# A change to a kernel

A Trainium2 kernel in raw Bass for eight cores. Each change is traced through the code before it is run; then its result is given, and at the end why.

## The inputs

From the reference program:

~~~python
kernel_name = 'mk_xattn_seq_d4_seqx_r8_9e0278'
~~~

The reference program's inputs, by name, type and shape, before any split over the cores:

~~~text
x: float32 [4, 512, 128]
ctx_1024: float32 [4, 154, 128]
L0_xattn_w_qkv: float32 [128, 384]
L0_xattn_b_qkv: float32 [384]
L0_xattn_w_ckv: float32 [128, 256]
L0_xattn_b_ckv: float32 [256]
L0_xattn_g1: float32 [128]
L0_xattn_be1: float32 [128]
L0_xattn_g2: float32 [128]
L0_xattn_be2: float32 [128]
L0_xattn_gf: float32 [128]
L0_xattn_bf: float32 [128]
L0_xattn_w1: float32 [128, 512]
L0_xattn_b1: float32 [512]
L0_xattn_w2: float32 [512, 128]
L0_xattn_b2: float32 [128]
L1_xattn_Wq1: float32 [128, 128]
L1_xattn_Wkv1: float32 [128, 256]
L1_xattn_Wo1: float32 [128, 128]
L1_xattn_bo1: float32 [128]
L1_xattn_Wq2: float32 [128, 128]
L1_xattn_Wkv2: float32 [128, 256]
L1_xattn_Wo2: float32 [128, 128]
L1_xattn_bo2: float32 [128]
L1_xattn_Wff1: float32 [128, 1024]
L1_xattn_bff1: float32 [1024]
L1_xattn_Wff2: float32 [512, 128]
L1_xattn_bff2: float32 [128]
L1_xattn_ln1_s: float32 [128]
L1_xattn_ln1_b: float32 [128]
L1_xattn_ln2_s: float32 [128]
L1_xattn_ln2_b: float32 [128]
L1_xattn_ln3_s: float32 [128]
L1_xattn_ln3_b: float32 [128]
L2_xattn_wq_m: float32 [128, 128]
L2_xattn_bq_m: float32 [128]
L2_xattn_wk_m: float32 [128, 128]
L2_xattn_bk_m: float32 [128]
L2_xattn_wv_m: float32 [128, 128]
L2_xattn_bv_m: float32 [128]
L2_xattn_g_m: float32 [128]
L2_xattn_b_m: float32 [128]
L2_xattn_wq_c: float32 [128, 128]
L2_xattn_bq_c: float32 [128]
L2_xattn_wk_c: float32 [128, 128]
L2_xattn_bk_c: float32 [128]
L2_xattn_wv_c: float32 [128, 128]
L2_xattn_bv_c: float32 [128]
L2_xattn_g_c: float32 [128]
L2_xattn_b_c: float32 [128]
L2_xattn_f0_w: float32 [128, 128]
L2_xattn_f0_b: float32 [128]
L2_xattn_f1_w: float32 [128, 128]
L2_xattn_f1_b: float32 [128]
L2_xattn_g_d: float32 [128]
L2_xattn_b_d: float32 [128]
L3_xattn_Wq: float32 [128, 128]
L3_xattn_Wk: float32 [128, 128]
L3_xattn_Wv: float32 [128, 128]
~~~

## The kernel

This version passes the check below. Parts that the changes do not touch are left out, as marked.

~~~python
from contextlib import ExitStack
import concourse.bass as bass
from concourse import mybir
F32 = mybir.dt.float32
BF16 = mybir.dt.bfloat16
ALU = mybir.AluOpType
ACT = mybir.ActivationFunctionType
AX = mybir.AxisListType
CORES = 8
P = 128
B, T, D = 4, 512, 128
SHARE = CORES // B
HALVES = 2
HT = T // HALVES
TPH = HT // P
NT = T // P
OT = T // SHARE // P
S = 154
SB = S - P
KB = 32
H, DH = 16, 8
PAIRS = H // 2
GROUPS = H // 4
TERMS = 6
KR = TERMS * DH
# ... lines 26 to 29 left out
ONES = 1.0019378662109375
FC = 4
EPS = 1e-5
# ... lines 33 to 39 stand in the diff
STACKED = 16 * 2
SLOTS = 6
OPERANDS = ([("k", a, h) for a in (CAUSAL, SELF) for h in range(HALVES)]
            + [("q", a, h) for a in (CAUSAL, SELF, CROSS) for h in range(HALVES)] + [("kc", l) for l in range(2)])
RAW_LEFT = [OPERANDS.index(key) for key in (("k", CAUSAL, 0), ("q", CAUSAL, 0), ("kc", 0))]
# ... lines 45 to 74 left out
SET_COLUMNS = [sum(n for _, n in s) for s in WEIGHT_SETS]
WEIGHT_AT = {}
for _set, _names in enumerate(WEIGHT_SETS):
    _at = 0
    for _name, _n in _names:
# ... lines 80 to 91 stand in the diff
        return [(j, t, "both") for j in range(4) for t in range(TPH)]
# ... lines 93 to 104 stand in the diff
        return 0
    return max(0, kt - TPH * hf) * P
def diagonal(c, kt):
    a, hf, _ = round_of(c)
    return a == CAUSAL and kt not in ("A", "B") and kt >= TPH * hf
ENGINES = ("PE", "ACT", "DVE", "POOL", "SP")
SLACK = 0.15
MODE_SWITCH = 0.1
TABLE_LOAD = 1.28
FILLER = 0.11
# ... lines 115 to 121 stand in the diff
def small_tiles(job):
    return job[0] in ("PV", "nm", "vc", "sel") or job[0] == "ST" and job[2] == "B"
AHEAD = {
}
# ... lines 126 to 132 stand in the diff
SEM_HOP = 0.07
PE_LATENCY = 0.15
DMA_TIME = 2.8
def plan():
    jobs = {}
    def mm(n, count=1, fp32=True):
        return ("PE", count * (0.005 + n / (592 if fp32 else 2390)))
    def act(n, count=1, columns=0):
        return ("ACT", count * (0.14 + 0.095 * columns + n / 1215))
    def dve(n, count=1):
        return ("DVE", count * (0.1 + n / 960))
# ... lines 144 to 147 left out
    def add(job, bank, stages, deps, lag=0.0):
        merged = []
        for engine, cost in stages:
            if merged and merged[-1][0] == engine:
                cost += merged.pop()[1]
            merged.append((engine, cost))
        jobs[job] = (bank, merged, [d for d in deps if d], lag)
    def norm(k, t, src, affine=True):
# ... lines 156 to 186 left out
    for key, time, after in ((("k", CAUSAL, 1), 0.9, ("sel", "kc", 0, 0)), (("k", SELF, 0), 0.9, ("nm", 0)), (("kc", 1), 0.6, ("nm", 0))):
# ... lines 188 to 193 left out
    for hf in range(HALVES):
# ... lines 195 to 201 left out
        for what in "qk":
            split((what, CAUSAL, hf), HT, turned + [("load", "w0")])
        add(("v", CAUSAL, hf), "R", [mm(P, 2), dve(HT)], turned + [("load", "bc0"), ("v_ones",),
                                                                   None if hf else ("sel", "k", CAUSAL, 0, 0)])
    add(("ctxT",), "R", [mm(P, 1.05), act(S)], [("load", "ctx")])
    split(("kc", 0), S, [("ctxT",), ("load", "w1"), ("col",)])
    add(("vc", 0), "R", [mm(D, 5), dve(P, 5)], [("ctxT",), ("load", "w1"), ("load", "bc0"), ("v_ones",),
                                                ("sel", "kc", 0, 0)])
# ... lines 210 to 216 stand in the diff
            norm(2, t, ("hat", 1, t), False)
            add(("bias", "b2", t), None, [pool(P)], [("hat", 2, t)])
            add(("turn", 2, t), "R", [mm(P, 0.55), act(P, 1, 2)], [("hat", 2, t)])
            add(("hid", t), "R", [mm(FC * P, 1, False), mm(P, 4), act(FC * P)], [("turn", 2, t), ("split",)])
            add(("ffn", 0, t), "R", [mm(D, 4), dve(P)], [("hid", t), ("bias", "b2", t)])
# ... lines 222 to 225 left out
        split(("k", SELF, hf), HT, turned)
# ... lines 227 to 242 left out
            add(("gate", t), "AB", [mm(2 * P, 2, False), mm(P, 4), act(2 * P, 2), dve(2 * P, 2), dve_sb(FC * P), ("DVE", SEM_HOP)],
                [("turn", 5, t), ("lin", t)])
# ... lines 245 to 283 left out
    steps = [(c, kt) for c in range(ROUNDS) for kt in key_tiles(c)]
    for c in range(ROUNDS):
        a, hf, g = round_of(c)
# ... lines 287 to 289 left out
        if a == CAUSAL:
            ready.append(("mask",))
            ready += [there("k", a, h) for h in range(hf + 1)] + [there("kc", 0)]
        elif a == CROSS:
            ready += [there("kc", 1)]
        units = []
        for u in max_units(c):
            key = ("S", c, *u)
# ... lines 298 to 308 stand in the diff
            n = HT - first_query(c, kt)
            columns = n if kt == "B" else 4 * n
            add(("ST", c, kt), "AB", [mm(n, 1 if kt == "B" else 4, False), act(columns)], [("nm", c), before,
                ("PV", *steps[steps.index((c, kt)) - SLOTS]) if steps.index((c, kt)) >= SLOTS else None])
            before = ("ST", c, kt)
            if diagonal(c, kt):
# ... lines 315 to 325 stand in the diff
            followers[d].append(j)
    rank = {}
    def way(j):
        if (j, 0) not in rank:
            _, stages, _, lag = jobs[j]
            rest = lag + max((way(f) for f in followers[j]), default=0.0)
            for i in reversed(range(len(stages))):
                rest += stages[i][1] + SEM_HOP
# ... lines 334 to 343 left out
    for job in jobs:
# ... lines 345 to 347 left out
    waiting = {j: len(set(d)) for j, (_, _, d, _) in jobs.items()}
    ready = {(j, 0): 0.0 for j in jobs if not waiting[j]}
    tiled, table = False, "exp"
    while ready:
# ... lines 352 to 365 left out
                               - STAY * (o[1] == "PE" and small_tiles(o[2]) != tiled)
# ... lines 367 to 381 left out
        order[e].append(j)
        now = clock[e] + SEM_HOP + (PE_LATENCY if e == "PE" else 0.0)
        if e == "PE" and bank:
# ... lines 385 to 388 left out
            continue
        done[j] = now + lag
        if j[0] == "acc":
# ... lines 392 to 398 stand in the diff
    assert len(done) == len(jobs), "jobs that wait for one another"
    return {e: order[e] for e in ENGINES}, banks, done, busy, fillers
def four_cross_attention_blocks(nc: bass.Bass, out: bass.AP, x_in, ctx_in, mask_in, rows_in, bc_in, weights_in):
    ORDER, BANK_OF, _, _, FILLERS = plan()
    nth = {}
    for engine in ENGINES:
        seen = {}
        for job in ORDER[engine]:
            seen[job[0]] = seen.get(job[0], 0) + 1
            nth[(engine, job)] = seen[job[0]]
    with ExitStack() as ctx:
        def sb(name, shape, dt=F32):
            return ctx.enter_context(nc.sbuf_tensor(name, shape, dt))
        def sem(name):
            return ctx.enter_context(nc.semaphore(name))
        x = sb("x", [P, NT, D])
        tm = sb("tm", [P, NT, D])
# ... lines 416 to 439 left out
        v_self = sb("v_self", [P, 2, NT, H, DH + 1])
        vc_a = sb("vc_a", [P, 2, H, DH + 1])
        vc_b = sb("vc_b", [P, 2, GROUPS, DH + 1])
        E = sb("E", [P, SLOTS, 4, HT])
        raw = sb("raw", [P, 12, HT])
        parts = sb("parts", [P, 12, 3, HT], BF16)
        hid0 = sb("hid0", [P, HALVES, FC, HT])
# ... lines 447 to 453 stand in the diff
        ve = sb("ve", [P, NT])
# ... lines 455 to 461 stand in the diff
        vd = sb("vd", [P, NT, D])
        qd = sb("qd", [P, OT * P])
        kx = {a: sb("kx_" + a, [P, S]) for a in "cd"}
# ... lines 465 to 468 left out
        late = sb("late", [P, 2, OT * T])
        probs = late[:, 0].rearrange("p (t k) -> p t k", t=OT)
        probs_t = late[:, 1].rearrange("p (t k n) -> p t k n", t=OT, k=NT)
# ... lines 472 to 499 left out
        def half(buf, hf):
# ... lines 501 to 518 left out
        x_loaded = [sem(f"x_loaded{i}") for i in range(HALVES)]
# ... lines 520 to 539 left out
        op_no = {key: i for i, key in enumerate(OPERANDS)}
# ... lines 541 to 545 left out
        max_joined = sem("max_joined")
        nm_step = sem("nm_step")
        nm_ready = sem("nm_ready")
# ... lines 549 to 554 stand in the diff
        var_eps = sem("var_eps")
        rstd_ready = sem("rstd_ready")
        scaled = sem("scaled")
# ... lines 558 to 569 left out
        for job in ORDER["PE"]:
# ... lines 571 to 578 left out
        def await_bank(eng, key):
            u, n = turn[key]
            eng.wait_ge(filled[u], n)
            return bank(u)
        def fills(key):
            return filled[turn[key][0]]
        def frees(key):
            return freed[turn[key][0]]
        def await_taken(eng, key):
            u, n = turn[key]
            eng.wait_ge(freed[u], n)
        def await_hat(eng, k, t):
            eng.wait_ge(hat_ready, nth[("DVE", ("hat", k, t))])
        def await_biased(eng, key, t):
            eng.wait_ge(x_biased, nth[("POOL", ("bias", key, t))])
# ... lines 594 to 607 left out
        def await_slot(eng, c, kt):
# ... lines 609 to 612 left out
            if k == key_tiles(r)[-1]:
                await_bank(eng, ("acc", r))
# ... lines 615 to 633 left out
        def pe_turn(pe, job):
            _, k, t = job
            if k in (0, 2, 3, 4, 5, 8, 9, 10):
# ... lines 637 to 643 stand in the diff
            ps = claim(pe, job)
            pe.transpose(ps[:, 0:P], src[:, t, :], ident[:, :]).then_inc(fills(job), 1)
        def pe_project(pe, job):
            what, a, hf = job
            k, *at = PROJ[a]
            name, o = at["qkv".index(what)]
# ... lines 650 to 690 left out
        def pe_scores_for_max(pe, job):
            _, c, j, i, what = job
            a, hf, g = round_of(c)
            h = 4 * g + j
            q = q_stack[0:STACK, HALVES * a + hf, h, :]
            k = k_stack[0:STACK, min(a, 1), h // 2, :]
            await_operand(pe, ("q", a, hf), g)
            if a != CROSS and what != "ctx":
                for b in ([i] if what == "half" else range(hf + 1) if a == CAUSAL else range(HALVES)):
# ... lines 700 to 705 stand in the diff
            ps = claim(pe, job)
            if what == "ctx":
                for t in range(TPH):
                    mm = pe.matmul(ps[:, t * S:(t + 1) * S], q[:, t * P:(t + 1) * P], kc,
                                   start=True, stop=True)
            elif what == "half":
                for t in range(TPH):
# ... lines 713 to 723 left out
        def pe_turn_max(pe, job):
            c = job[1]
            pe.wait_ge(nm_ready, nth[("POOL", job)])
# ... lines 727 to 735 left out
        def pe_shifted_scores(pe, job):
# ... lines 737 to 739 left out
            await_taken(pe, ("nm", c))
            ps = claim(pe, job)
            q0 = first_query(c, kt)
            for j in range(4):
# ... lines 744 to 749 left out
                k = kc_stack[0:STACK, l, h // 2, 0:P] if kt == "A" else k_stack[0:STACK, a, h // 2, kt * P:(kt + 1) * P]
                mm = pe.matmul(ps[:, j * HT:j * HT + HT - q0], k, q, start=True, stop=True)
            mm.then_inc(fills(job), 1)
        def pe_weighted_values(pe, job):
            _, c, kt = job
            a, hf, g = round_of(c)
            l = min(a, 1)
            e = slot(c, kt)
            first, last = kt == key_tiles(c)[0], kt == key_tiles(c)[-1]
# ... lines 759 to 765 stand in the diff
            await_taken(pe, ("ST", c, kt))
            if diagonal(c, kt):
                pe.wait_ge(cut_done, nth[("DVE", ("cut", c, kt))])
            ps = bank("ACC")
            q0 = first_query(c, kt)
            for j in range(4):
                h = 4 * g + j
                o = ps[KB * j:KB * j + DH + 1, q0:HT]
                if kt == "B":
# ... lines 775 to 805 left out
        def pe_ffn_out(pe, job):
            _, l, t = job
            w = pe_weight(pe, "L1_xattn_Wff2" if l else "L0_xattn_w2")
            if l:
                pe.wait_ge(hidden_ready, nth[("DVE", ("gate", t))])
            else:
                await_taken(pe, ("hid", t))
# ... lines 813 to 817 left out
        def pe_token_major(pe, job, src, w):
            pe.matmul(claim(pe, job)[:, 0:D], src, w, start=True, stop=True).then_inc(fills(job), 1)
        def pe_feature_major(pe, job, w, src):
            ps = claim(pe, job)
            pe.matmul(ps[:, 0:src.shape[-1]], w, src, start=True, stop=True).then_inc(fills(job), 1)
# ... lines 823 to 841 left out
        def pe_turn_probs(pe, job):
            _, a, t = job
            await_taken(pe, ("Sd", a, t))
# ... lines 845 to 866 left out
        def pe_job(pe, job):
# ... lines 868 to 914 left out
            elif what == "wo":
                _, a, t = job
                w = pe_weight(pe, "L1_xattn_Wo1" if a == SELF else "L1_xattn_Wo2")
                await_taken(pe, ("turn", 11 if a == SELF else 12, t))
# ... lines 919 to 969 left out
            elif what == "h2":
# ... lines 971 to 975 left out
                await_taken(pe, ("h1", t))
# ... lines 977 to 986 left out
        TABLE_AFTER = {("pt", "c"): ACT.Gelu, ("h2",): ACT.Exp}
        free_columns = iter(range(12))
        def act_fetch_for_next(act, job):
            if job[0:-1] in TABLE_AFTER and all(ORDER["ACT"].index(job) >= ORDER["ACT"].index((*job[0:-1], t))
                                                for t in range(OT)):
                act_fetch(act, TABLE_AFTER[job[0:-1]])
        def act_fetch(act, function):
# ... lines 994 to 1000 stand in the diff
            last, following = max(i for i in users if i <= at), next((i for i in users if i > at), None)
            if following is None or any(j[0:2] == ("turn", 2) for j in ORDER["ACT"][last:at]):
                return None
            had, needs = (TABLES[ORDER["ACT"][i][0]] for i in (last, following))
            return needs if needs != had else None
        def act_turn(act, job):
            _, k, t = job
            ps = await_bank(act, job)[:, 0:P]
# ... lines 1009 to 1015 left out
            r.then_inc(frees(job), 1)
            if k == 2 and table_to_fetch(job) == ACT.Gelu:
                act_fetch(act, ACT.Gelu)
        def act_lead(act, job, scale, bias):
            o = op_no[job]
            m = S if job[0] == "kc" else HT
            ps = await_bank(act, job)[:, 0:m]
            if job[0:2] == ("q", CAUSAL):
                act.activation(raw[:, o, 0:m], ps, IDN, bias=bias, scale=scale)
            act.activation(parts[:, o, 0, 0:m], ps, IDN, bias=bias, scale=scale).then_inc(lead_ready[o], 1)
        def act_job(act, job):
            what = job[0]
            if what == "col":
                ps = await_bank(act, job)
                b = at_col["L0_xattn_b_qkv"]
                act.mul(colx[:, 0:1], ps[:, b:b + 1], HEAD_SCALE[CAUSAL]).then_inc(q_bias_ready, 1)
                act.copy(col[:, :], ps[:, 0:ALL_ROWS]).then_inc(frees(job), 1)
            elif what == "ctxT":
                ps = await_bank(act, job)
                act.copy(ctx_t[:, :], ps[:, 0:S]).then_inc(frees(job), 1)
# ... lines 1036 to 1047 left out
            elif what == "sel":
                key, g = job[1:-1], job[-1]
                ps = await_bank(act, job)[0:STACK]
# ... lines 1051 to 1058 left out
                i.then_inc(frees(job), 1)
            elif what == "mid":
                o = op_no[job[1:]]
                m = S if job[1] == "kc" else HT
                await_taken(act, job[1:])
                act.copy(parts[:, o, 1, 0:m], raw[:, o, 0:m]).then_inc(mid_ready[o], 1)
# ... lines 1065 to 1070 stand in the diff
                i.then_inc(frees(job), 1)
            elif what == "ST":
                _, c, kt = job
                ps = await_bank(act, job)
                await_slot(act, c, kt)
                e = slot(c, kt)
                if kt == "B":
                    r = act.activation(e[:, 0, :], ps[:, 0:HT], ACT.Exp)
                else:
# ... lines 1080 to 1085 stand in the diff
                if c >= 2:
                    await_bank(act, ("out", c - 2))
                act.copy(acc_s[:, c % 2, :], ps[:, 0:HT]).then_inc(frees(job), 1)
                await_taken(act, job)
                act.sem_inc(acc_copied, 1)
            elif what == "hid":
                t = job[1]
                ps = await_bank(act, job).rearrange("p (m t) -> p m t", m=FC)
                act.activation(hidden(t), ps, ACT.Gelu).then_inc(frees(job), 1)
                if table_to_fetch(job) == ACT.Exp:
                    act_fetch(act, ACT.Exp)
            elif what == "lin":
                t = job[1]
                of_slot = [j[1] for j in ORDER["ACT"] if j[0] == "lin" and j[1] % 2 == t % 2]
                if of_slot.index(t) > 0:
                    act.wait_ge(hidden_ready, nth[("DVE", ("gate", of_slot[of_slot.index(t) - 1]))])
                ps = await_bank(act, job).rearrange("p (m t) -> p m t", m=FC)
                act.mul(lin_s[:, t % 2], ps, 0.5).then_inc(frees(job), 1)
            elif what == "gate":
                t = job[1]
                act.wait_ge(gate_half, nth[("PE", job)])
                ps = bank(turn[job][0])
                for i in range(2):
                    if i:
                        await_bank(act, job)
                    act.activation(gate_half_of(hidden(t), i), gate_bank(ps, i), ACT.Tanh, scale=0.851)\
                       .then_inc(tanh_ready, 1)
            elif what == "kd":
                ps = await_bank(act, job)
                act.activation(kd[:, tile_cols(job[1])], ps[:, 0:P], IDN, bias=colv("L2_xattn_bk_m")).then_inc(frees(job), 1)
            elif what == "qd":
                ps = await_bank(act, job)
                act.wait_ge(colx_ready, COLX)
                act.activation(qd[:, own(job[2])], ps[:, 0:P], IDN, bias=colx[:, 1:2], scale=0.125).then_inc(frees(job), 1)
            elif what == "wqT":
                ps = await_bank(act, job)
                act.wait_ge(parts_ready[RAW_LEFT[0]], 1)
                act.copy(wq_t[job[1]], ps[:, 0:P]).then_inc(frees(job), 1)
            elif what == "kw":
                ps = await_bank(act, job)
                act.wait_ge(parts_ready[RAW_LEFT[1 + "cd".index(job[1])]], 1)
                act.mul(kw[job[1]], ps[:, 0:S], 0.125 if job[1] == "c" else float(D) ** -0.5).then_inc(frees(job), 1)
            elif what == "kx":
                a = job[1]
                ps = await_bank(act, job)
                act.activation(kx[a][:, :], ps[:, 0:S], IDN,
                               bias=colv("L2_xattn_bk_c") if a == "c" else 0.0).then_inc(frees(job), 1)
            elif what == "Sd":
                _, a, t = job
                act.wait_ge(dmaxed, nth[("DVE", job)])
                ps = await_bank(act, job)
                act.activation(probs[:, t, 0:KEYS[a]], ps[:, 0:KEYS[a]], ACT.Exp,
                               bias=nmx[:, t:t + 1], accum_out=rsum[:, t:t + 1]).then_inc(frees(job), 1)
            elif what == "pt":
                _, a, t = job
                ps = await_bank(act, job).rearrange("p (k n) -> p k n", k=NT)
# ... lines 1142 to 1146 left out
                r.then_inc(frees(job), 1)
            elif what == "h1":
                ps = await_bank(act, job)
                act.activation(qd[:, own(job[1])], ps[:, 0:P], ACT.Gelu, bias=colv("L2_xattn_f0_b"))\
                   .then_inc(frees(job), 1)
            elif what == "h2":
                ps = await_bank(act, job)
                act.activation(to[:, job[1], :], ps[:, 0:D], ACT.Gelu).then_inc(frees(job), 1)
# ... lines 1155 to 1164 left out
        def norm_src(k, t):
            return (to if k >= 6 else xb if k == 2 else x)[:, t, :]
# ... lines 1167 to 1169 left out
        def dve_moments(dve, job):
            _, k, t = job
            src = norm_src(k, t)
            if k == 0:
                dve.wait_ge(x_loaded[t // TPH], 16)
            elif k == 1:
                dve.wait_ge(x_attended, nth[("DVE", ("att", t))])
# ... lines 1177 to 1180 left out
            elif k in (4, 5):
                await_taken(dve, ("wo", SELF if k == 4 else CROSS, t))
            elif k in (6, 8):
                await_taken(dve, ("pv", "m" if k == 6 else "c", t))
            else:
                await_taken(dve, ("h2", t))
                dve.tensor_tensor(to[:, t, :], to[:, t, :], xo[:, t, :], ALU.add).then_inc(h2_added, 1)
                dve.wait_ge(h2_added, sum(j[0:2] == ("mom", 10) for j in ORDER["DVE"][0:ORDER["DVE"].index(job) + 1]))
            dve.bn_stats(st[:, t, :], src).then_inc(stats_done, 1)
            dve.wait_ge(stats_done, nth[("DVE", job)])
            dve.bn_aggr(mv[:, t, :], st[:, t, :]).then_inc(moments, 1)
            dve.wait_ge(moments, nth[("DVE", job)])
            dve.tensor_scalar(ve[:, t:t + 1], mv[:, t, 1:2], EPS, None, ALU.add).then_inc(var_eps, 1)
        def dve_scaled(dve, job):
            _, k, t = job
# ... lines 1196 to 1202 stand in the diff
            src = norm_src(k, t)
            dve.wait_ge(rstd_ready, nth[("POOL", ("rstd", k, t))])
            if k not in AFFINE:
                dve.tensor_scalar(tm[:, t, :], src, mv[:, t, 0:1], rs[:, t:t + 1], ALU.subtract, ALU.mult)\
                   .then_inc(hat_ready, 1)
                return
            plus = AFFINE[k][1]
            dst = (xb if k == 1 else to if plus is None else xo)[:, t, :]
# ... lines 1211 to 1217 stand in the diff
            _, c, j, i, what = job
            a, hf, _ = round_of(c)
            ps = await_bank(dve, job)
            if what == "ctx":
# ... lines 1222 to 1228 stand in the diff
            dve.tensor_reduce(o, src, AX.X, ALU.max).then_inc(frees(job), 1)
        def dve_values(dve, job):
            _, a, hf = job
            ps = await_bank(dve, job)[:, 0:TPH * D].rearrange("p (t h d) -> p t h d", t=TPH, d=DH)
            o = v_self[:, a, TPH * hf:TPH * hf + TPH, :, 0:DH]
            if a == CAUSAL:
                dve.wait_ge(bc_loaded[0], 16)
                bias = bcv("L0_xattn_b_qkv").rearrange("p (h d) -> p h d", d=DH).unsqueeze(1)
                r = dve.tensor_tensor(o, ps, bias.to_broadcast([P, TPH, H, DH]), ALU.add)
            else:
                r = dve.tensor_copy(o, ps)
            r.then_inc(frees(job), 1)
        def dve_context_values(dve, job):
            l = job[1]
            ps = await_bank(dve, job)
            dve.wait_ge(bc_loaded[0], 16)
            bias = bcv("L0_xattn_b_ckv")
            o, src = vc_a[:, l, :, 0:DH], ps[:, 0:D].rearrange("p (h d) -> p h d", d=DH)
# ... lines 1247 to 1250 left out
            src = ps[:, D:2 * D].rearrange("p (g j d) -> p g j d", g=GROUPS, d=DH)
# ... lines 1252 to 1259 left out
            r.then_inc(frees(job), 1)
# ... lines 1261 to 1263 left out
        def dve_residual(dve, job, biased, t):
            ps = await_bank(dve, job)[:, 0:D]
            await_biased(dve, biased, t)
            dve.tensor_tensor(x[:, t, :], ps, xb[:, t, :], ALU.add).then_inc(frees(job), 1)
        def dve_job(dve, job):
# ... lines 1269 to 1280 left out
            elif what == "sels":
# ... lines 1282 to 1287 left out
                src = ident32.rearrange("p (i par r) -> p i par r", i=2, r=DH)
# ... lines 1289 to 1297 left out
            elif what == "kept":
                ps = await_bank(dve, job)
                dve.tensor_scalar(kept[:, :], ps[:, 0:P], 0.0, 3.0e38, ALU.is_equal, ALU.mult).then_inc(frees(job), 1)
            elif what == "cut":
                _, c, kt = job
                await_taken(dve, ("kept",))
                await_taken(dve, ("ST", c, kt))
                e = slot(c, kt)[:, :, 0:P]
                dve.tensor_tensor(e, e, kept[:, :].unsqueeze(1).to_broadcast([P, 4, P]), ALU.min).then_inc(cut_done, 1)
# ... lines 1307 to 1314 left out
            elif what in ("q", "k", "kc"):
# ... lines 1316 to 1328 left out
                i.then_inc(frees(job), 1)
# ... lines 1330 to 1338 left out
            elif what == "sel":
                key, g = job[1:-1], job[-1]
                n = S if key[0] == "kc" else HT
                ps = await_bank(dve, job)[0:STACK, 0:2 * n].rearrange("p (i t) -> p i t", i=2)
# ... lines 1343 to 1345 left out
                dve.tensor_scalar(o, ps, neg_rows[0:STACK, :], None, ALU.add).then_inc(frees(job), 1)
            elif what == "vc":
                dve_context_values(dve, job)
            elif what == "S":
                dve_unit_max(dve, job)
# ... lines 1351 to 1362 stand in the diff
                dve.tensor_tensor(o, ps[:, :, :, 0:DH],
                                  rden[:, n % 2].unsqueeze(3).to_broadcast([P, TPH, 4, DH]), ALU.mult)\
                   .then_inc(frees(job), 1)
            elif what == "att":
                t = job[1]
                for g in range(GROUPS):
                    await_taken(dve, ("out", GROUPS * (t // TPH) + g))
                dve.tensor_tensor(x[:, t, :], x[:, t, :], tm[:, t, :], ALU.add).then_inc(x_attended, 1)
# ... lines 1371 to 1374 left out
            elif what == "gate":
# ... lines 1376 to 1378 left out
                for i in range(2):
                    dve.wait_ge(tanh_ready, 2 * (nth[("ACT", job)] - 1) + i + 1)
                    lin = gate_half_of(lin_s[:, t % 2], i)
                    dve.tensor_tensor(lin, gate_bank(ps, i), lin, ALU.mult).then_inc(gated, 1)
                dve.wait_ge(gated, 2 * n)
                dve.sem_inc(freed[turn[job][0]], 1)
                dve.scalar_tensor_tensor(out=hidden(t), in0=hidden(t), scalar=1.0, in1=lin_s[:, t % 2],
                                         op0=ALU.add, op1=ALU.mult).then_inc(hidden_ready, 1)
            elif what == "vd":
                ps = await_bank(dve, job)[:, 0:D]
                dve.tensor_tensor(vd[:, job[1], :], ps, bcv("L2_xattn_bv_m"), ALU.add).then_inc(frees(job), 1)
            elif what == "own":
                dve.tensor_copy(xo[:, job[1], :], await_bank(dve, job)[:, 0:D]).then_inc(frees(job), 1)
            elif what == "vx":
                a = job[1]
                ps = await_bank(dve, job)
# ... lines 1395 to 1400 left out
                r.then_inc(frees(job), 1)
            elif what == "Sd":
                _, a, t = job
                ps = await_bank(dve, job)
                dve.tensor_reduce(nmx[:, t:t + 1], ps[:, 0:KEYS[a]], AX.X, ALU.max, negate=True).then_inc(dmaxed, 1)
            elif what == "pv":
                _, a, t = job
                await_taken(dve, ("Sd", a, t))
                dve.reciprocal(rinv[:, t:t + 1], rsum[:, t:t + 1]).then_inc(rinv_ready, 1)
                dve.wait_ge(rinv_ready, nth[("DVE", job)])
                ps = await_bank(dve, job)
                dve.scalar_tensor_tensor(out=to[:, t, :], in0=ps[:, 0:D], scalar=rinv[:, t:t + 1], in1=xo[:, t, :],
                                         op0=ALU.mult, op1=ALU.add).then_inc(frees(job), 1)
# ... lines 1414 to 1419 left out
        def pool_bias(pool, job):
# ... lines 1421 to 1426 left out
            elif key == "c":
                await_hat(pool, 7, t)
            else:
# ... lines 1430 to 1435 stand in the diff
                if nth[("POOL", job)] == 1:
                    await_taken(pool, ("sel", "kc", 0, 0))
                if job[1] == "k":
# ... lines 1439 to 1442 left out
            elif what == "qzero":
                if nth[("POOL", job)] == 1:
# ... lines 1445 to 1447 left out
            elif what == "colx":
                await_taken(pool, ("col",))
                for o, src in ((1, colv("L2_xattn_bq_m")), (2, colv("L2_xattn_bq_c"))):
                    pool.tensor_scalar(colx[:, o:o + 1], src, 0.125, None, ALU.mult).then_inc(colx_ready, 1)
            elif what == "split":
                pool.wait_ge(rows_loaded, 16)
                pool.wait_ge(rows_again, 32)
                pool.tensor_scalar(row_terms[:, :], rows[:, :], 1.0, None, ALU.mult).then_inc(rows_split, 1)
                pool.wait_ge(rows_split, 1)
                pool.tensor_tensor(row_rest[:, :], rows[:, :], row_terms[:, :], ALU.subtract).then_inc(rows_split, 1)
                pool.wait_ge(rows_split, 2)
                second, third = slice(KB, 2 * KB), slice(2 * KB, 3 * KB)
                pool.tensor_scalar(row_terms[second, :], row_rest[second, :], 1.0, None, ALU.mult).then_inc(rows_split, 1)
                pool.tensor_scalar(row_terms[third, :], row_rest[third, :], 1.0, None, ALU.mult).then_inc(rows_split, 1)
# ... lines 1462 to 1465 left out
                pool.tensor_scalar(row_terms[third, :], row_rest[third, :], 1.0, None, ALU.mult).then_inc(rows_split, 1)
                pool.wait_ge(rows_split, 6)
            elif what == "rstd":
                t = job[2]
                pool.wait_ge(var_eps, nth[("DVE", ("mom", *job[1:]))])
                pool.tensor_tensor(rs[:, t:t + 1], ve[:, t:t + 1], nhalf[:, 0:1], ALU.pow).then_inc(rstd_ready, 1)
            elif what == "bias":
                pool_bias(pool, job)
# ... lines 1474 to 1489 stand in the diff
            pool.memset(identb[:, :], 0.0).then_inc(consts, 1)
            pool.wait_ge(consts, 2)
            for m in (ident, identb):
# ... lines 1493 to 1496 left out
            for job in ORDER["POOL"]:
# ... lines 1498 to 1511 left out
        def sp_job(sp, job):
# ... lines 1513 to 1521 left out
            elif what == "mid":
# ... lines 1523 to 1526 left out
                for slot0, n, part, same in Q_RUNS if key[0] == "q" else K_RUNS:
                    sp.wait_ge((lead_ready, mid_ready, parts_ready)[part if same else n - 1][o], 1)
                    src = parts[:, o, part:part + (1 if same else n), 0:m]
                    sp.dma_start(dram[:, slot0:slot0 + n, :], src.to_broadcast([P, n, m]) if same else src)\
                      .then_inc(bounced[o], 16)
            elif what == "stk":
# ... lines 1533 to 1535 left out
                if key[0] == "q":
                    sp.wait_ge(q_zeroed, nth[("POOL", ("qzero", HALVES * key[1] + key[2]))])
                else:
                    sp.wait_ge(ones_rows, nth[("POOL", ("ones", *key))])
                sp.wait_ge(bounced[o], BOUNCED)
                src = dram.rearrange("(pr par r) k t -> par (r k) pr t", par=2, r=DH)
                for par in range(2):
                    sp.dma_start(stack(par), src[par]).then_inc(stacked[o], 16)
# ... lines 1544 to 1548 left out
        def _(sp):
            xv = x_in.rearrange("(t p) d -> p t d", p=P)
            for hf in range(HALVES):
                sp.dma_start(half(x, hf), half(xv, hf)).then_inc(x_loaded[hf], 16)
# ... lines 1553 to 1556 left out
            sp.wait_ge(stored, 16 * OT)
# ... lines 1558 to 1578 left out
    for core in range(CORES):
# ... lines 1580 to 1587 left out
    for core in range(CORES):
# ... lines 1589 to 1591 left out
~~~

## The check

Each version is built for the chip and then run in the instruction-level simulator with its race detector on. The run must end, and the outputs must be finite and agree with the reference within bounds. A version can fail by a data race, a semaphore race, a deadlock, NaN or inf, wrong values, a read of memory that it has not written, or a refusal by the build. The simulator fills memory that was never written with NaN and refuses most reads of bytes that still belong to an earlier tile.

## Change 1, to the kernel above

~~~diff
--- before.py
+++ after.py
@@ -33,7 +33,9 @@
 MASKED = -1.0e30
 CAUSAL, SELF, CROSS = 0, 1, 2
 HEAD_SCALE = {CAUSAL: float(DH) ** -0.5, SELF: 0.125, CROSS: 0.125}
-ROUNDS = 3 * HALVES * GROUPS
+PASSES = ((CAUSAL, 0, None), (CAUSAL, 1, None), (SELF, 0, 0), (SELF, 0, 1), (SELF, 1, None), (CROSS, 0, None),
+          (CROSS, 1, None))
+ROUNDS = len(PASSES) * GROUPS
 Q_RUNS = ((0, 3, 0, True), (3, 2, 1, True), (5, 1, 2, True))
 K_RUNS = ((5, 1, 0, False), (3, 2, 0, False), (0, 3, 0, False))
 BOUNCED = 16 * len(Q_RUNS)
@@ -80,12 +82,18 @@
         WEIGHT_AT[_name] = (_set, _at, _n)
         _at += _n
 def round_of(c):
-    return c // (HALVES * GROUPS), c // GROUPS % HALVES, c % GROUPS
+    return (*PASSES[c // GROUPS][0:2], c % GROUPS)
+def part_of(c):
+    return PASSES[c // GROUPS][2]
+def last_round(a, hf, g):
+    return max(i for i, p in enumerate(PASSES) if p[0:2] == (a, hf)) * GROUPS + g
 def key_tiles(c):
     a, hf, _ = round_of(c)
     if a == CAUSAL:
         return tuple(range(TPH * (hf + 1))) + ("A", "B")
-    return tuple(range(NT)) if a == SELF else ("A", "B")
+    if a == SELF:
+        return tuple(range(NT)) if part_of(c) is None else tuple(range(TPH * part_of(c), TPH * (part_of(c) + 1)))
+    return ("A", "B")
 def max_units(c):
     a, hf, _ = round_of(c)
     if a == CAUSAL and hf == 0:
@@ -93,12 +101,12 @@
     if a == CAUSAL:
         return [u for j in range(4) for u in ((j, 0, "self"), (j, 1, "self"), (j, 0, "ctx"))]
     if a == SELF and hf == 0:
-        return [(j, kh, "half") for kh in range(HALVES) for j in range(4)]
+        return [(j, part_of(c), "half") for j in range(4)]
     if a == SELF:
         return [(j, t, "self") for j in range(4) for t in range(TPH)]
     return [(j, 0, "ctx") for j in range(4)]
 def joined(c):
-    return round_of(c)[0:2] in ((CAUSAL, 1), (SELF, 0))
+    return round_of(c)[0:2] == (CAUSAL, 1)
 def first_query(c, kt):
     a, hf, _ = round_of(c)
     if a != CAUSAL or kt in ("A", "B"):
@@ -115,7 +123,7 @@
 FILLED_SHARE = 0.85
 FILLED_FROM = 0.4
 TABLE_STAY = 3.0
-TABLE_OF = {"ST": "exp", "gate": "exp", "hid": "gelu", "Sd": "exp", "h1": "gelu", "h2": "gelu"}
+TABLE_OF = {"ST": "exp", "scale": "exp", "gate": "exp", "hid": "gelu", "Sd": "exp", "h1": "gelu", "h2": "gelu"}
 BEGIN = {"PE": 1.95, "ACT": 3.2, "DVE": 1.4, "POOL": 1.9, "SP": 2.7}
 COLD_UNTIL = 7.0
 STAY = 2.0
@@ -126,7 +134,7 @@
 def group_of(job):
     what = job[0]
     if what in ("S", "nm", "ST", "PV", "acc", "out"):
-        return (what, *round_of(job[1])[0:2])
+        return (what, *PASSES[job[1] // GROUPS])
     return job[0:4] if what in ("sel", "mid", "stk") else job
 ROTATING = ("R0", "R1", "R2")
 PAIRED = ("A", "B")
@@ -210,7 +218,7 @@
     split(("kc", 1), S, [("ctxT",), ("later",)])
     add(("vc", 1), "R", [mm(D, 5), dve(P, 5)], [("ctxT",), ("later",)])
     for hf in range(HALVES):
-        outs = [[("out", GROUPS * (HALVES * a + hf) + g) for g in range(GROUPS)] for a in range(3)]
+        outs = [[("out", last_round(a, hf, g)) for g in range(GROUPS)] for a in range(3)]
         for t in tiles_of(hf):
             add(("att", t), None, [dve(P)], outs[CAUSAL])
             norm(1, t, ("att", t))
@@ -298,11 +306,21 @@
             need = list(ready)
             if a == SELF:
                 need += [there("k", a, h) for h in ([u[1]] if u[2] == "half" else range(HALVES))]
+            if part_of(c) == 1:
+                need += [("nm", c - GROUPS)]
             n = {"both": (u[1] + 1) * P + S, "ctx": 2 * S, "half": T,
                  "self": T if a == SELF else (u[1] + TPH + 1) * P}[u[2]]
             add(key, "R", [mm(n + P * (a == CAUSAL and u[2] != "ctx"), 1, False), dve(n)], need)
             units.append(key)
-        add(("nm", c), "R", ([dve(8)] if joined(c) else []) + [("POOL", 0.67 + 2 * SEM_HOP), ("PE", 0.17), act(2 * HT, 2)], units)
+        if part_of(c) == 1:
+            units.append(("ST", c - GROUPS, TPH - 1))
+        add(("nm", c), "R", ([dve(8)] if joined(c) or part_of(c) == 1 else [])
+            + [("POOL", (0.93 if part_of(c) == 1 else 0.67) + 2 * SEM_HOP), ("PE", 0.17), act(2 * HT, 2)], units)
+        if part_of(c) == 0:
+            add(("nma", c), None, [("POOL", 0.25)], [("nm", c)])
+        if part_of(c) == 1:
+            add(("scale", c), None, [("POOL", 0.5 + SEM_HOP), act(8), ("DVE", 0.25)],
+                [("nm", c), ("nma", c - GROUPS), ("out", c - GROUPS)])
         before = ("ST", c - 1, key_tiles(c - 1)[-1]) if c else None
         pv = ("acc", c - 1) if c else None
         for i, kt in enumerate(key_tiles(c)):
@@ -315,11 +333,12 @@
                 add(("cut", c, kt), None, [dve_sb(4 * P)], [before, ("kept",)])
             add(("PV", c, kt), "ACC" if i == 0 else None, [("PE", 0.01 + n / 592)],
                 [("cut", c, kt) if diagonal(c, kt) else before, pv] + ([("v", a, hf), ("v", a, 0)] if a == CAUSAL else
-                                [("v", a, 0), ("v", a, 1)] if a == SELF else [])
+                                [("v", a, h) for h in range(HALVES) if part_of(c) in (None, h)] if a == SELF else [])
                 + ([("vc", min(a, 1))] if a != SELF else []))
             pv = ("PV", c, kt)
         add(("acc", c), None, [act(HT)], [pv, ("out", c - 2) if c >= 2 else None])
-        add(("out", c), "R", [mm(P, 1.05), ("DVE", 0.25 + SEM_HOP)], [("acc", c)])
+        add(("out", c), "R", [mm(P, 1.05), ("DVE", {None: 0.25, 0: 0.11, 1: 0.5}[part_of(c)] + SEM_HOP)],
+            [("acc", c), ("scale", c) if part_of(c) == 1 else None])
     followers = {j: [] for j in jobs}
     for j, (_, _, deps, _) in jobs.items():
         for d in deps:
@@ -392,7 +411,7 @@
             free["ACC"] = now
         elif bank and j[0] != "PV":
             free[banks[j]] = now
-        for f in set(followers[j]):
+        for f in dict.fromkeys(followers[j]):
             waiting[f] -= 1
             if not waiting[f]:
                 ready[(f, 0)] = max(done[d] for d in jobs[f][2]) if jobs[f][2] else 0.0
@@ -447,7 +466,10 @@
         acc_s = sb("acc_s", [P, 2, HT])
         mx = sb("mx", [P, ROUNDS, 2, TPH, 4])
         nm = sb("nm", [P, ROUNDS, TPH, 4, NEG], BF16)
-        nmr = sb("nmr", [P, ROUNDS, TPH, 4])
+        nmr = sb("nmr", [P, 4, TPH, 4])
+        nma = sb("nma", [P, GROUPS, TPH, 4])
+        nmd = sb("nmd", [P, GROUPS, TPH, 4])
+        first_sums = sb("first_sums", [P, GROUPS, TPH, 4, DH + 1])
         rden = sb("rden", [P, 2, TPH, 4])
         st = sb("st", [P, NT, 6])
         mv = sb("mv", [P, NT, 2])
@@ -455,7 +477,6 @@
         rs = sb("rs", [P, NT])
         xo = sb("xo", [P, OT, D])
         to = sb("to", [P, OT, D])
-        t1 = sb("t1", [P, OT, D])
         xob = sb("xob", [P, OT, D])
         fo = sb("fo", [P, OT * P])
         kd = sb("kd", [P, T])
@@ -549,6 +570,11 @@
         slot_read = sem("slot_read")
         acc_copied = sem("acc_copied")
         rden_ready = sem("rden_ready")
+        nma_ready = sem("nma_ready")
+        nmd_step = sem("nmd_step")
+        factor_ready = sem("factor_ready")
+        sums_scaled = sem("sums_scaled")
+        sums_joined = sem("sums_joined")
         x_attended = sem("x_attended")
         stats_done = sem("stats_done")
         moments = sem("moments")
@@ -637,7 +663,7 @@
                 await_hat(pe, {8: 7}.get(k, k), t)
             elif k in (11, 12):
                 for g in range(GROUPS):
-                    await_taken(pe, ("out", GROUPS * (HALVES * (k - 10) + t // TPH) + g))
+                    await_taken(pe, ("out", last_round(k - 10, t // TPH, g)))
             else:
                 await_taken(pe, ("ffn", 1, t))
             src = xo if k in (8, 9, 10) else x if k == 7 else tm
@@ -700,6 +726,8 @@
                     await_operand(pe, ("k", a, b), g)
             if what in ("both", "ctx"):
                 await_operand(pe, ("kc", min(a, 1)), g)
+            if part_of(c) == 1:
+                await_taken(pe, ("nm", c - GROUPS))
             if a == CAUSAL:
                 pe.wait_ge(mask_ready, 1)
             kc = kc_stack[0:STACK, min(a, 1), h // 2, :]
@@ -759,7 +787,7 @@
             if first:
                 claim(pe, ("acc", c))
                 if a != CROSS:
-                    for b in range(hf + 1) if a == CAUSAL else range(HALVES):
+                    for b in range(hf + 1) if a == CAUSAL else range(HALVES) if part_of(c) is None else (part_of(c),):
                         await_taken(pe, ("v", a, b))
                 if a != SELF:
                     pe.wait_ge(vc_cleared, 4 * nth[("DVE", ("vc", l))])
@@ -994,7 +1022,7 @@
             o = next(free_columns)
             act.wait_ge(consts, 5)
             act.activation(unused[:, o:o + 1], nhalf[:, 0:1], function)
-        TABLES = {"ST": ACT.Exp, "hid": ACT.Gelu, "gate": ACT.Exp}
+        TABLES = {"ST": ACT.Exp, "scale": ACT.Exp, "hid": ACT.Gelu, "gate": ACT.Exp}
         def table_to_fetch(job):
             at = ORDER["ACT"].index(job)
             users = [i for i, j in enumerate(ORDER["ACT"]) if j[0] in TABLES]
@@ -1065,6 +1093,8 @@
             elif what == "nm":
                 ps = await_bank(act, job)
                 a, hf, g = round_of(job[1])
+                if part_of(job[1]) == 1:
+                    await_bank(act, ("ST", job[1] - GROUPS, TPH - 1))
                 for r in (0, TILE_ROWS):
                     i = act.copy(q_stack[r:r + NEG, HALVES * a + hf, 4 * g + r // TILE_ROWS:4 * g + 4:2, :],
                                  ps.bitcast(BF16)[r:r + NEG, 0:2 * HT].rearrange("p (i t) -> p i t", i=2))
@@ -1080,6 +1110,11 @@
                     m = HT - first_query(c, kt)
                     r = act.activation(e[:, :, 0:m], ps.rearrange("p (j t) -> p j t", j=4)[:, :, 0:m], ACT.Exp)
                 r.then_inc(frees(job), 1)
+            elif what == "scale":
+                c = job[1]
+                act.wait_ge(nmd_step, 2 * nth[("POOL", job)])
+                d = nmd[:, c % GROUPS]
+                act.activation(d, d, ACT.Exp).then_inc(factor_ready, 1)
             elif what == "acc":
                 c = job[1]
                 ps = await_bank(act, job)
@@ -1196,7 +1231,7 @@
             if k == 1:
                 dve.wait_ge(bc_loaded[1], 16)
             dve.wait_ge(moments, nth[("DVE", ("mom", k, t))])
-            dve.scalar_tensor_tensor(out=(tm if k == 1 else t1)[:, t, :], in0=norm_src(k, t), scalar=mv[:, t, 0:1],
+            dve.scalar_tensor_tensor(out=tm[:, t, :], in0=norm_src(k, t), scalar=mv[:, t, 0:1],
                                      in1=bcv(AFFINE[k][0]), op0=ALU.subtract, op1=ALU.mult).then_inc(scaled, 1)
         def dve_hat(dve, job):
             _, k, t = job
@@ -1211,7 +1246,7 @@
             dve.wait_ge(scaled, nth[("DVE", ("scl", k, t))])
             if plus is None:
                 await_biased(dve, "m" if k == 6 else "c", t)
-            dve.scalar_tensor_tensor(out=dst, in0=(tm if k == 1 else t1)[:, t, :], scalar=rs[:, t:t + 1],
+            dve.scalar_tensor_tensor(out=dst, in0=tm[:, t, :], scalar=rs[:, t:t + 1],
                                      in1=xob[:, t, :] if plus is None else bcv(plus),
                                      op0=ALU.mult, op1=ALU.add).then_inc(hat_ready, 1)
         def dve_unit_max(dve, job):
@@ -1222,7 +1257,7 @@
                 w = 1 if joined(c) else 0
                 o, src = mx[:, c, w, :, j], ps[:, 0:TPH * S].rearrange("p (t s) -> p t s", s=S)
             elif what == "half":
-                o, src = mx[:, c, i, :, j], ps.rearrange("p (t s) -> p t s", s=HT)
+                o, src = mx[:, c, 0, :, j], ps.rearrange("p (t s) -> p t s", s=HT)
             else:
                 m = T if a == SELF else (TPH * hf + i + 1) * P + (S if what == "both" else 0)
                 o, src = mx[:, c, 0, i, j:j + 1], ps[:, 0:m]
@@ -1351,12 +1386,32 @@
             elif what == "nm":
                 c = job[1]
                 await_max_units(dve, c)
-                dve.tensor_tensor(mx[:, c, 0], mx[:, c, 0], mx[:, c, 1], ALU.max).then_inc(max_joined, 1)
+                if joined(c):
+                    dve.tensor_tensor(mx[:, c, 0], mx[:, c, 0], mx[:, c, 1], ALU.max).then_inc(max_joined, 1)
+                else:
+                    dve.tensor_scalar(mx[:, c, 0], mx[:, c, 0], 0.0, None, ALU.max).then_inc(max_joined, 1)
+            elif what == "scale":
+                c = job[1]
+                dve.wait_ge(factor_ready, nth[("ACT", job)])
+                await_taken(dve, ("out", c - GROUPS))
+                u = first_sums[:, c % GROUPS]
+                dve.tensor_tensor(u, u, nmd[:, c % GROUPS].unsqueeze(3).to_broadcast([P, TPH, 4, DH + 1]), ALU.mult)\
+                   .then_inc(sums_scaled, 1)
             elif what == "out":
                 c = job[1]
                 _, hf, g = round_of(c)
-                n = nth[("DVE", job)]
                 ps = await_bank(dve, job)[:, 0:HT].rearrange("p (t j e) -> p t j e", t=TPH, e=KB)
+                u = first_sums[:, g]
+                if part_of(c) == 0:
+                    dve.tensor_copy(u, ps[:, :, :, 0:DH + 1]).then_inc(frees(job), 1)
+                    return
+                if part_of(c) == 1:
+                    dve.wait_ge(sums_scaled, nth[("DVE", ("scale", c))])
+                    dve.tensor_tensor(u, ps[:, :, :, 0:DH + 1], u, ALU.add).then_inc(sums_joined, 1)
+                    dve.wait_ge(sums_joined, sum(j[0] == "out" and part_of(j[1]) == 1
+                                                 for j in ORDER["DVE"][0:ORDER["DVE"].index(job) + 1]))
+                    ps = u
+                n = sum(j[0] == "out" and part_of(j[1]) != 0 for j in ORDER["DVE"][0:ORDER["DVE"].index(job) + 1])
                 dve.reciprocal(rden[:, n % 2], ps[:, :, :, DH]).then_inc(rden_ready, 1)
                 dve.wait_ge(rden_ready, n)
                 o = half(tm, hf)[:, :, KB * g:KB * g + KB].rearrange("p t (j d) -> p t j d", d=DH)
@@ -1430,6 +1485,9 @@
                 await_taken(pool, {"bo1": ("ffn", 0, t), "bo2": ("wo", SELF, t), "bff2": ("wo", CROSS, t)}[key])
             o, src = (xob, xo) if key in "mc" else (xb, x)
             pool.tensor_tensor(o[:, t, :], src[:, t, :], bcv(BIASES[key]), ALU.add).then_inc(x_biased, 1)
+        def nm_steps(job):
+            return sum(3 if part_of(j[1]) == 1 else 2
+                       for j in ORDER["POOL"][0:ORDER["POOL"].index(job) + 1] if j[0] == "nm")
         def pool_job(pool, job):
             what = job[0]
             if what == "ones":
@@ -1474,16 +1532,33 @@
             elif what == "nm":
                 c = job[1]
                 n = nth[("POOL", job)]
-                if joined(c):
+                if joined(c) or part_of(c) == 1:
                     pool.wait_ge(max_joined, nth[("DVE", job)])
                 else:
                     await_max_units(pool, c)
-                m, hi, lo, r = mx[:, c, 0], nm[:, c, :, :, 0], nm[:, c, :, :, 1], nmr[:, c]
+                m, hi, lo, r = mx[:, c, 0], nm[:, c, :, :, 0], nm[:, c, :, :, 1], nmr[:, c % 4]
+                steps = nm_steps(job)
+                if part_of(c) == 1:
+                    pool.wait_ge(nma_ready, nth[("POOL", ("nma", c - GROUPS))])
+                    pool.tensor_tensor(m, m, nma[:, c % GROUPS], ALU.subtract).then_inc(nm_step, 1)
+                    pool.wait_ge(nm_step, steps - 2)
                 pool.tensor_scalar(hi, m, -1.0, None, ALU.mult).then_inc(nm_step, 1)
-                pool.wait_ge(nm_step, 2 * n - 1)
+                pool.wait_ge(nm_step, steps - 1)
                 pool.tensor_tensor(r, m, hi, ALU.add).then_inc(nm_step, 1)
-                pool.wait_ge(nm_step, 2 * n)
+                pool.wait_ge(nm_step, steps)
                 pool.tensor_scalar(lo, r, -1.0, None, ALU.mult).then_inc(nm_ready, 1)
+            elif what == "nma":
+                c = job[1]
+                pool.wait_ge(nm_ready, nth[("POOL", ("nm", c))])
+                pool.tensor_tensor(nma[:, c % GROUPS], nm[:, c, :, :, 0], nm[:, c, :, :, 1], ALU.add)\
+                    .then_inc(nma_ready, 1)
+            elif what == "scale":
+                c, n = job[1], nth[("POOL", job)]
+                d = nmd[:, c % GROUPS]
+                pool.wait_ge(nm_ready, nth[("POOL", ("nm", c))])
+                pool.tensor_tensor(d, nm[:, c, :, :, 0], nm[:, c, :, :, 1], ALU.add).then_inc(nmd_step, 1)
+                pool.wait_ge(nmd_step, 2 * n - 1)
+                pool.tensor_tensor(d, d, nma[:, c % GROUPS], ALU.subtract).then_inc(nmd_step, 1)
         @block.gpsimd
         def _(pool):
             pool.memset(ident[:, :], 0.0).then_inc(consts, 1)
~~~

### Trace

1. The diff in order.
   - `PASSES` gives 7 passes, so ROUNDS = 28 (was 24). SELF half 0 becomes rounds 8-11 (key tiles 0,1) and 12-15 (tiles 2,3).
   - `key_tiles`, `max_units` and `joined` follow. `TABLE_OF` and `TABLES` gain "scale", and `group_of` is keyed by pass.
   - The plan gets `last_round`, dependencies on `("nm", c-GROUPS)` and `("ST", c-GROUPS, TPH-1)`, and new jobs "nma" and "scale".
   - The follower loop uses `dict.fromkeys`.
   - Buffers: `nmr` shrinks to 4 entries, `nma`, `nmd` and `first_sums` are new, and `t1` is replaced by `tm`. Five semaphores are new.
   - PE waits change for turns 11/12, S and PV. ACT changes "nm" and adds "scale". DVE changes "half", "nm" and "out" and adds "scale". POOL changes "nm" and adds "nma" and "scale".

2. Indices. Round 8: `PASSES[2]` = (SELF,0,0), g = 0, tiles (0,1). Round 12: part 1, tiles (2,3). Round 15 is the last of the pair. Round 16 is (SELF,1,None), and 27 is (CROSS,1), g = 3. `last_round(SELF,0,g)` = 12+g, `last_round(CROSS,1,g)` = 24+g. The causal wait `GROUPS*(t//TPH)+g` still covers rounds 0-7.

3. Is the arithmetic of the second pass right? For c = 12 the S matmul reads `q_stack[0:STACK,...]`, whose negative-maximum rows already hold -m1, since PE does `await_taken(pe, ("nm", c - GROUPS))`. ST uses the same q and k stacks, so the unit gives S - m1. DVE takes the row maximum, then `ALU.max` with 0.0: max(S2 - m1, 0). POOL subtracts `nma` = hi + lo = -m1, giving max(S2, m1) = m2. The new hi and lo are -m2. Scale: d = -m2 + m1 <= 0, exp(d) <= 1, the right factor for first sums and denominators. No overflow arises.

4. Could ACT overwrite the q rows while pass 0 still reads them? ACT "nm" for 12 does `await_bank(act, job)` and then `await_bank(act, ("ST", 8, 1))`. TPH-1 = 1 is pass 0's last tile, and matmuls complete in program order (the Trainium skill, TensorE page), so ST(8,0) is covered too. The S units of round 12 are covered by the chain S, DVE, POOL, PE transpose, ACT. The plan holds the same ST dependency, because it is appended to `units`.

5. Counts on `nm_step`. Each non-part-1 job adds 2, part 1 adds 3; `nm_steps` sums exactly that. If rounds 0-11 come first: 24 increments. Round 12: steps = 27, waits at 25 after the subtract, 26 after hi, 27 after r. Round 13: 28, 29, 30. A later whole round: 2 more. `max_joined` rises once per DVE "nm" job, and the DVE stage exists for `joined(c) or part_of(c) == 1`, the same condition as the POOL wait. Counts agree.

6. `nmr[:, c % 4]` is reused every four rounds. The write for c+4 follows the wait on hi of c+4, a POOL instruction behind lo of c. All of these work per partition, so the same Q7 core serves reader and writer, and each core takes its instructions strictly in order. The wait on hi of c+4 also covers lo of c, so this closes.

7. "nma": POOL waits `nm_ready` at the ordinal of nm(c), then writes `nma`, incrementing `nma_ready`. Both hi and lo are complete by then. "scale" reads nm after the same sort of wait; `nma` was already awaited by nm(c), which precedes scale by dependency. `nmd_step`: job n waits 2n-1, and ACT waits 2n; ACT writes exp in place with `factor_ready`. DVE waits on that plus `("out", c-GROUPS)`.

8. Can POOL hang on `nma_ready`? nm(12) waits for nma(8), yet the plan's dependencies of nm(12) do not name nma(8). If nma(8) were sorted behind nm(12) on POOL, POOL would stop. nma(8) becomes ready as soon as nm(8) ends. nm(12) needs, after that same end, four fp32 matmuls (about 0.87 us) and four DVE maxima of 0.63 us (2.5 us), a DVE join, and ST(8,1). nma costs 0.25 us. The selection rule is partly left out, so this is not proven, but nma has some 3 us of lead and little competes with it.

9. "out". For c = 8 DVE copies `ps[:, :, :, 0:9]` into `first_sums[:,0]`, both [128,2,4,9], freeing the bank once. For c = 12 it waits `sums_scaled`, adds PSUM and SBUF (one PSUM input), waits `sums_joined` at its ordinal, then sets `ps = u`. The last multiply increments `frees` once, after the bank read. n counts only outs with part != 0 in DVE order, matching `rden_ready`, which part 0 never increments. `dve.reciprocal` and the multiply read u after the wait. The dependency out(12) on scale(12) is in the plan.

10. PV for round 8 awaits only v half 0, and tiles 0,1 lie in it; round 12 awaits half 1 for tiles 2,3. `first` and `last` follow `key_tiles`, so each pass opens a fresh accumulation. `acc_s[:, c % 2]` keeps its wait on out c-2.

11. `t1` to `tm`: norms with k >= 6 write `tm[:, t]`, t in 0..1. Does PE still read tm there? The last reader of each tile is turn 5. Norm 6 waits on pv "m", which needs keys of all tiles from turn 7, each after `("ffn", 1, t)`, itself after gate and turn 5. The read has ended. The following hat waits `scaled`, so write and read on DVE are fenced.

12. Memory growth per partition: mx +256, nm +128 if NEG = 2 (its definition is left out), nmr -640, nma +128, nmd +128, first_sums +1152, t1 -1024: +128 bytes. The total cannot be formed from the printed lines. ACT table fetches draw from `iter(range(12))`; scale is an exp user beside ST, so it seldom adds a fetch. The follower loop visits each distinct follower once, matching `len(set(d))`.

13. Operands: POOL touches only SBUF; `nmd...unsqueeze(3)` broadcasts to 9; bf16 nm inputs go to fp32 outputs. Legal throughout.

14. Weighing: the riskiest new access is the rewrite of the q rows between the passes, closed by `await_bank(act, ("ST", job[1] - GROUPS, TPH - 1))`. The residual doubt is the POOL order of nma against nm, then space. Neither is shown to fail, so the forecast is a pass.

Verdict before the run: it passes the check (chance of passing: 80 in 100).

### Result

The version passed the check.

## Why change 1 passed

A near version failed with a data race:

~~~text
RaceCondition: Single-core race (core 0)
READ(mx) without proper synchronization with prior op WRITE(mx) which is DVE instruction #295, but this READ is only synchronized with DVE instructions through #294.
Prior Instruction I-5141 : DVE TensorScalarPtr wait:S[bank_freed_R0]>=58 out=[dt.float32@mx_set+192:[[448, 128], [1, 8]]] in=[dt.float32@mx_set+192:[[448, 128], [1, 8]], 0] op0=AluOpType.max reverse0=False op1=AluOpType.bypass reverse1=False apply_transpose=False is_tensor_scalar_addr=False is_scalar_tensor_tensor=False is_tensor_tensor_scan=False negate_second_output=False  update:S[max_joined]++1
[cut]
~~~

From that version to this one:

~~~diff
--- before.py
+++ after.py
@@ -1533,5 +1533,5 @@
                 c = job[1]
                 n = nth[("POOL", job)]
-                if joined(c):
+                if joined(c) or part_of(c) == 1:
                     pool.wait_ge(max_joined, nth[("DVE", job)])
                 else:
~~~

The weak place is the second SELF pass over half 0. DVE clamps the round's row maxima in place with `dve.tensor_scalar(mx[:, c, 0], mx[:, c, 0], 0.0, None, ALU.max).then_inc(max_joined, 1)`, and POOL then reads and rewrites the same `mx` in the subtract of `nma`. The rule, from the message, is that a read on another engine must be ordered after the last write of those bytes. `if joined(c) or part_of(c) == 1:` does this: POOL waits `max_joined` at the ordinal of that DVE job, and DVE increments it once per "nm" job.

In the near version the condition was `if joined(c):`, and `joined(c)` is false for rounds 12-15. POOL went to `await_max_units`, which waits for the unit reductions and not for the clamp. The message shows this: the read is ordered through DVE #294, while the clamp is #295, `op0=AluOpType.max`, updating `max_joined`. One round of `mx` holds 16 elements, so offset 192 is round 12, and 28 rounds give the 448 stride. The reader is likely POOL's subtract, since the message does not print it. On a chip POOL could likely use or overwrite an unclamped value (not run).

The trace in hindsight. The forecast was right. Step 5 decided it: the DVE "nm" stage and the POOL wait on `max_joined` share "the same condition". Step 14 ranked the q-row rewrite as riskiest, while the near version broke at the wait that step 5 had closed.
Step 8 is false in "four fp32 matmuls": the unit is added with `mm(..., 1, False)`, so the non-fp32 divisor 2390 applies, giving about 0.88 us for four; fp32 would give about 3.48 us.
Step 8 also rests on left-out selection lines, step 11 partly on left-out waits, and step 12 guesses that scale "seldom adds a fetch". The pass settles, for the simulator, the doubts over the order of `nma` and over space.

To carry over. When a change adds an in-place step between a reduction and its consumer on another engine, check that the consumer's wait condition covers every case in which the new step runs, not only the producer's earlier writes.
